# A change to a kernel

A Trainium2 kernel in raw Bass. Each change is traced through the code before it is run; then its result is given, and at the end why.

## The inputs

From the reference program:

~~~python
kernel_name = 'mk_flamingo_gated_d1_seqx_r4_3d3011'
~~~

The reference program's inputs, by name, type and shape:

~~~text
x: float32 [4, 512, 512]
ctx_1024: float32 [4, 512, 256]
g_xattn: float32 [1]
g_ffn: float32 [1]
L0_xattn_in_proj_w: float32 [512, 256]
L0_xattn_conv_w: float32 [512, 4]
L0_xattn_conv_b: float32 [512]
L0_xattn_x_proj_w: float32 [48, 512]
L0_xattn_dt_proj_w: float32 [512, 16]
L0_xattn_dt_proj_b: float32 [512]
L0_xattn_A_log: float32 [512, 16]
L0_xattn_D: float32 [512]
L0_ffn_Wr: float32 [32, 512]
L0_ffn_U: float32 [32, 512, 16]
L0_ffn_V: float32 [32, 16, 512]
L0_ffn_attr: float32 [32, 32]
L0_ffn_Wa: float32 [1, 32]
~~~

## The kernel

This version passes the check below. Parts that the changes do not touch are left out, as marked.

~~~python
from contextlib import ExitStack
import concourse.bass as bass
from concourse import mybir
ALU = mybir.AluOpType
ACT = mybir.ActivationFunctionType
F32 = mybir.dt.float32
I32 = mybir.dt.int32
U32 = mybir.dt.uint32
P = 128
Q = 4
EPS = 1e-5
GATE_EPS = 1e-8
RING = 12
DECAYS = 3
BANKS = 3
U_RING = 6
POOL_SETS = [[2, 5], [1, 3, 5, 7], [1, 3, 5, 7], [0, 2, 3, 5, 6]]
def flamingo(nc, x, ctx_t, g_xattn, g_ffn, in_w_t, conv_w, conv_b, x_w_t, dt_w_t, dt_b, a_log, d_skip,
             router_t, u_w, v_w, attr_t, attr_w, out):
    B, L, E = x.shape
    DM = ctx_t.shape[1]
    KD = DM // P
    DR = dt_w_t.shape[0]
    NS = a_log.shape[1]
    S = router_t.shape[1]
    R = u_w.shape[1] // S
    AD = attr_t.shape[0]
    TAPS = conv_w.shape[1]
    BROW = 32
    PAIRS = NS // 2
    TILES = B * Q
    BLOCKS = B * Q
    H = L // 2
    PHASE = [(b, k, 0, L) for b in range(B - 1) for k in range(Q)]
    PHASE += [(B - 1, k, c0, H) for c0 in (0, H) for k in range(Q)]
    F = len(PHASE)
    LAST = F - 1
    SPLIT = Q * (B - 1)
    EARLY = TILES - 2
    assert L == E == Q * P and S * R == Q * P and TAPS == 4 and NS == 16
    def rows_ready(T):
        return Q * (T // Q + 1) if T < EARLY else F
    def pool_pairs(b):
        return POOL_SETS[b]
    def pe_pairs(b):
        return [p for p in range(PAIRS) if p not in POOL_SETS[b]]
    def by_act(b, p):
        return b > 0 and p == pe_pairs(b)[-1]
    def on_pool(f, n):
        return n // 2 in POOL_SETS[PHASE[f][0]]
    def on_dve(f, n):
        return f == 0 and n < 2
    PE_TILES = [(f, n) for f in range(F) for n in range(NS) if not on_pool(f, n) and not on_dve(f, n)]
    POOL_TILES = [(f, p) for f in range(F) for p in pool_pairs(PHASE[f][0])]
    DIAGONALS = [(0, p) for p in pe_pairs(0)[1:] + [0]]
# ... lines 56 to 58 left out
    PE_LAST = dict(PE_TILES)
    def position(tile):
        return NS * tile[0] + tile[1]
    def first_phase(b):
        return PHASE.index((b, 0, 0, L if b + 1 < B else H))
    PAIRS_BY_DVE = [(LAST, 7)]
    PAIRS_BY_DVE += [(f, p) for f in range(SPLIT, F) for p in (1, 4)]
    PAIRS_BY_DVE += [(f, 1) for f in range(Q - 1, SPLIT)] + [(f, 5) for f in range(Q - 1, SPLIT, Q)]
    C_BY_DVE = [(f, n) for f in range(F) for n in range(NS) if (f, n // 2) in PAIRS_BY_DVE]
    C_BY_POOL = [(f, p) for f in range(F) for p in range(PAIRS) if (f, p) not in PAIRS_BY_DVE]
# ... lines 69 to 72 left out
    STATS = {}
    for T in range(EARLY):
        STATS.setdefault(rows_ready(T) + (0, 0, 1, 2)[T % Q] if rows_ready(T) < F else rows_ready(T), []).append(T)
    TURN = {}
    def pass_through(kind, i):
        TURN[kind, i] = len(TURN)
    pass_through("b", 0)
    pass_through("du", 0)
    for f in range(F):
        if f:
            pass_through("sz", f - 1)
        if f >= 6:
            pass_through("hug", f - 6)
        if PHASE[f][1] == Q - 1 and f < SPLIT:
            pass_through("b", f // Q + 1)
        if f < LAST:
            pass_through("du", f + 1)
        if Q <= f < EARLY + Q:
            pass_through("h", f - Q)
    for kind, i in [("sz", LAST), ("h", 14), ("h", 15), ("hug", 14), ("hug", 15)]:
        pass_through(kind, i)
    HELD = {11: [0, 1], 12: [2, 3], 13: [4, 5], 14: [6], 15: [7]}
    with ExitStack() as ctx:
        def sb(name, shape, dt=F32):
            return ctx.enter_context(nc.sbuf_tensor(name, shape, dt))
        def psum(name, shape):
            return ctx.enter_context(nc.psum_tensor(name, shape, F32))
        def sem(name):
            return ctx.enter_context(nc.semaphore(name))
        ident = sb("ident", [P, P])
        iota_i = sb("iota_i", [P, S], I32)
        iota_f = sb("iota_f", [P, S])
        eps_c = sb("eps_c", [P, Q])
        minus_half = sb("minus_half", [P, Q])
        minus_one = sb("minus_one", [P, Q])
        table = sb("table", [P, 1])
        a_neg = sb("a_neg", [P, Q, NS])
        cw = sb("cw", [P, Q, TAPS])
        cb = sb("cb", [P, Q])
        dsk = sb("dsk", [P, Q])
        w_small = sb("w_small", [P, Q, BROW + 2 * NS])
        w_in = sb("w_in", [P, KD, E])
        w_dt = sb("w_dt", [DR + 1, E])
        router = sb("router", [P, Q, S])
        u_sb = sb("u_sb", [P, Q, S * R])
        v_sb = sb("v_sb", [P, Q, E])
        wa_sb = sb("wa_sb", [AD, 1])
        aw = sb("aw", [P, S])
        gx = sb("gx", [P, 1])
        gf = sb("gf", [P, 1])
        xs = sb("xs", [P, 2, Q, L])
        cx = sb("cx", [P, KD, L])
        u = sb("u", [P, U_RING, L])
        vsp = sb("vsp", [P, L])
        xd = sb("xd", [BROW + 2 * NS, L])
        one_row = sb("one_row", [BROW + 2 * NS, 1])
# ... lines 129 to 140 left out
        zmv = sb("zmv", [P, Q, 2])
        zv = sb("zv", [P, 2, Q])
        zr = sb("zr", [P, 2, 2, Q])
        zh = sb("zh", [P, L])
# ... lines 145 to 165 left out
        bc_rows = nc.dram_tensor("bc_rows", [B * 2 * NS, L], F32).ap()
        p_s = [psum(f"p_s{i}", [P, L]) for i in range(BANKS)]
        p_y = psum("p_y", [P, Q, P])
        p_v = psum("p_v", [P, E])
# ... lines 170 to 179 left out
        s_x = [[sem(f"x_loaded{i}_{k}") for k in range(Q)] for i in range(2)]
# ... lines 181 to 184 left out
        po_k = sem("pool_constants")
# ... lines 186 to 189 left out
        pe_xd = sem("pe_small_projected")
        pe_dt = sem("pe_dt_projected")
        pe_turn = sem("pe_turned")
# ... lines 193 to 200 left out
        ac_xd = sem("act_small_copied")
# ... lines 202 to 204 left out
        ac_diag = sem("act_diagonals")
        ac_z = sem("act_z")
        ac_skip = sem("act_d_u")
        ac_pre = sem("act_residual_placed")
        ac_h = sem("act_h")
        ac_e = sem("act_exp_scores")
        ac_out = sem("act_out")
        ve_tap = sem("dve_taps")
        ve_dl = sem("dve_delta")
        ve_zs = sem("dve_z_statistics")
        ve_du = sem("dve_du")
        ve_dbu = sem("dve_dbu")
        ve_scan = sem("dve_scanned")
        ve_cs = sem("dve_c_times_state")
        ve_kept = sem("dve_state_kept")
        ve_x2 = sem("dve_gated_y_and_residual")
        ve_fs = sem("dve_residual_statistics")
        ve_top = sem("dve_top")
        ve_g = sem("dve_gates")
        ve_hug = sem("dve_gated_hu")
        po_diag = sem("pool_diagonals")
        po_dbu = sem("pool_dbu")
        po_du = sem("pool_du")
        po_carry = sem("pool_state_carried")
        po_cs = sem("pool_c_times_state")
        po_zs = sem("pool_z_scale")
        po_fs = sem("pool_f_scale")
        bank_open = [p_s[0], p_s[1], p_s[2], p_v, p_f]
        def conv_bank(q):
            return bank_open[q] if q < 5 else p_pr
        def conv_v(q):
            return x2[:, q // Q, q % Q, :] if q < 5 else vsp[:, :]
        def close_place(T, which):
            return c_bc[:, Q * which + T % Q, :]
        def h_of(T):
            return h[:, :] if T < EARLY else close_place(T, 0)
        def ht_of(T):
            return h_t[:, :, :] if T < EARLY else close_place(T, 1).rearrange("p (k m) -> p k m", m=P)
        def hug_of(T):
            return hug[:, :] if T < EARLY else close_place(T, 2)
        def hugt_of(T):
            return hug_t[:, :, :] if T < EARLY else close_place(T, 3).rearrange("p (k m) -> p k m", m=P)
        def ot_of(T):
            return ot[:, :] if T < EARLY else state[:, T % Q, :]
        p_y_rows = p_y[:, :, :].rearrange("p t m -> p (t m)")
        v_close = {14: p_f, 15: p_v}
        hu_close = {14: p_pr, 15: p_s[0]}
        sc_close = {14: p_s[1], 15: p_y_rows}
        turn_close = {15: p_s[2]}
        def v_bank(T):
            return v_close.get(T, p_v)
        def hu_bank(T):
            return hu_close.get(T, p_f)
        def last_bank(cols):
            return p_v if cols.start == 0 else p_pr
        def sc_bank(T):
            return sc_close.get(T, p_f)
        def turn_bank(kind, i):
            if kind in ("h", "hug") and i in turn_close:
                return turn_close[i][:, :].rearrange("p (t m) -> p t m", m=P)
            return p_tr
        def x2_of(T):
            return x2[:, T // Q % 2, T % Q, :]
        def slot(g):
            return state[:, g % RING, :]
        def diagonals_of(p):
            return pair_b[:, p, :].rearrange("p (n t m) -> p n t m", n=2, m=P)
        def rows_of_b(p):
            return pair_b[:, p, :].rearrange("p (n l) -> p n l", n=2)
        def broadcasts_of_b(b, p):
            return sum(p in pool_pairs(a) for a in range(b + 1)) + (p == 0)
        ZOPS = 4
        FOPS = 3
        GOPS = 9
        def wait_for_bank(eng, g):
            if g >= BANKS:
                tile = ((g - BANKS) // NS, (g - BANKS) % NS)
                if tile in kept_by_dve:
                    eng.wait_ge(ve_kept, kept_by_dve[tile] + 1)
                if tile in c_by_dve:
                    eng.wait_ge(ve_cs, c_by_dve[tile] + 1)
                else:
                    eng.wait_ge(ve_scan, g - BANKS + 1)
        def wait_for_du(eng, f):
            if f:
                eng.wait_ge(po_du, f)
            else:
                eng.wait_ge(ve_du, 1)
        block = ctx.enter_context(nc.Block())
        @block.sync
        def _(eng):
            def load_ctx(b):
                eng.dma_start(cx[:, :, :], ctx_t[b].rearrange("(k p) l -> p k l", p=P)).then_inc(s_cx, 16)
            def load_x(b, k):
                eng.dma_start(xs[:, b % 2, k, :], x[b, k * P:(k + 1) * P, :]).then_inc(s_x[b % 2][k], 16)
            def store_bc(b):
                eng.wait_ge(ac_xd, b + 1)
                eng.dma_start(bc_rows[b * 2 * NS:(b + 1) * 2 * NS, :], xd[BROW:BROW + 2 * NS, :]).then_inc(s_cst, 16)
                eng.wait_ge(s_cst, 16 * (b + 1))
            def broadcast(b, row, dest):
                rows = bc_rows[b * 2 * NS + row:b * 2 * NS + row + 2, :].rearrange("a l -> (a l)")
                return eng.dma_start(dest.rearrange("p a l -> p (a l)"), rows.partition_broadcast(P))
            def broadcast_b(b, p):
                if b:
                    before = first_phase(b) - 1
                    if p in pool_pairs(b - 1):
                        eng.wait_ge(po_dbu, by_pool[before, p] + 1)
                    else:
                        eng.wait_ge(pe_dbu, by_pe[before, 2 * p + 1] + 1)
                broadcast(b, 2 * p, rows_of_b(p)).then_inc(s_bbc[p], 16)
            def broadcast_c(b, p):
                if b:
                    before = first_phase(b) - 1
                    if (before, p) in c_by_pool:
                        eng.wait_ge(po_cs, c_by_pool[before, p] + 1)
                    else:
                        eng.wait_ge(ve_cs, c_by_dve[before, 2 * p + 1] + 1)
                broadcast(b, NS + 2 * p, c_bc[:, 2 * p:2 * p + 2, :]).then_inc(s_cbc[p], 16)
            def store_out(T):
                eng.wait_ge(ac_out, T + 1)
                if T < TILES - 1:
                    eng.dma_start(out_rows[T * P:(T + 1) * P, :], ot_of(T)).then_inc(s_out, 16)
                else:
                    eng.dma_start(out_rows[T * P:(T + 1) * P, 0:H], ot_of(T)[:, 0:H]).then_inc(s_out, 16)
                    eng.wait_ge(ac_out, T + 2)
                    eng.dma_start(out_rows[T * P:(T + 1) * P, H:E], ot_of(T)[:, H:E]).then_inc(s_out, 16)
            by_rows = in_w_t.rearrange("(k p) e -> p k e", p=P)
# ... lines 332 to 388 left out
                    for j in range(Q):
                        load_x(b + 1, j)
                if turning:
                    for p in range(4, PAIRS):
                        broadcast_c(b + 1, p)
            for T in range(EARLY, TILES):
                store_out(T)
            eng.wait_ge(s_out, 16 * (TILES + 1))
        @block.gpsimd
        def _(eng):
            eng.memset(w_small[:, :, DR:BROW], 0.0).then_inc(po_k, 1)
            eng.memset(ident[:, :], 0.0).then_inc(po_k, 1)
            eng.memset(one_row[:, :], 0.0).then_inc(po_k, 1)
            eng.memset(eps_c[:, :], EPS).then_inc(po_k, 1)
            eng.memset(minus_half[:, :], -0.5).then_inc(po_k, 1)
            eng.memset(minus_one[:, :], -1.0).then_inc(po_k, 1)
            eng.iota(iota_i[:, :], [[1, S]], base=0, channel_multiplier=0).then_inc(po_k, 1)
            eng.wait_ge(po_k, 7)
            eng.affine_select(out=ident[:, :], in_=ident[:, :], compare_op=ALU.not_equal, fill=1.0, base=0,
                              pattern=[[-1, P]], channel_multiplier=1).then_inc(po_k, 1)
            eng.affine_select(out=one_row[:, :], in_=one_row[:, :], compare_op=ALU.not_equal, fill=1.0, base=-DR,
                              pattern=[[0, 1]], channel_multiplier=1).then_inc(po_k, 1)
            def diagonals(b, i):
                p = pe_pairs(b)[i]
                if by_act(b, p):
                    return
                if (b, p) == (0, 0):
                    eng.wait_ge(ve_dbu, 2)
                if i == 0 or b == 0:
                    eng.wait_ge(ac_turn, TURN["b", b] + 1)
                if b:
                    before = first_phase(b) - 1
                    if p in pool_pairs(b - 1):
                        eng.wait_ge(po_dbu, by_pool[before, p] + 1)
                    else:
                        eng.wait_ge(pe_dbu, by_pe[before, 2 * p + 1] + 1)
                rows = b_t[:, 2 * p:2 * p + 2, :].rearrange("p n t -> p (n t)")
                eng.affine_select(out=diagonals_of(p).rearrange("p n t m -> p (n t) m"),
                                  in_=rows.unsqueeze(2).to_broadcast([P, 2 * Q, P]),
                                  compare_op=ALU.is_equal, fill=0.0, base=0, pattern=[[0, 2 * Q], [-1, P]],
                                  channel_multiplier=1).then_inc(po_diag, 1)
            def times_u(f):
                b, k, c0, w = PHASE[f]
                eng.wait_ge(ve_dl, f + 1)
                eng.wait_ge(pe_turn, TURN["du", f - 1] + 1)
                eng.wait_ge(po_dbu, by_pool[f, pool_pairs(b)[0]])
                if f == 1:
                    eng.wait_ge(ve_dbu, 2)
                eng.tensor_tensor(du[:, 0:w], delta[:, f % 2, 0:w], u[:, (Q * b + k) % U_RING, c0:c0 + w],
                                  ALU.mult).then_inc(po_du, 1)
            def times_b(f, p):
                b, k, c0, w = PHASE[f]
# ... lines 441 to 450 left out
                eng.tensor_tensor(dbu[:, i % 2, :, 0:w], du[:, 0:w].unsqueeze(1).to_broadcast([P, 2, w]),
                                  rows_of_b(p)[:, :, c0:c0 + w], ALU.mult).then_inc(po_dbu, 1)
            def times_c(f, p):
                b, k, c0, w = PHASE[f]
                if (f, p) not in c_by_pool:
                    return
                g = NS * f + 2 * p
                eng.wait_ge(ve_scan, g + 2)
                if k == 0:
                    eng.wait_ge(s_cbc[p], 16 * (b + 1))
                pair = state[:, g % RING:g % RING + 2, 0:w]
                if c0 + w < L:
                    eng.tensor_copy(carry[:, k, 2 * p:2 * p + 2], pair[:, :, w - 1]).then_inc(po_carry, 1)
                    eng.wait_ge(po_carry, kept_by_pool[f, p] + 1)
                eng.tensor_tensor(pair, pair, c_bc[:, 2 * p:2 * p + 2, c0:c0 + w], ALU.mult).then_inc(po_cs, 1)
            def scale_of_z(b):
                eng.wait_ge(ve_zs, 2 * Q * (b + 1))
                if b >= 2:
                    eng.wait_ge(ac_z, Q * (b - 1))
                eng.tensor_tensor(zv[:, 0, :], zmv[:, :, 1], eps_c[:, :], ALU.add).then_inc(po_zs, 1)
                eng.wait_ge(po_zs, ZOPS * b + 1)
                eng.tensor_tensor(zr[:, b % 2, 0, :], zv[:, 0, :], minus_half[:, :], ALU.pow).then_inc(po_zs, 1)
                eng.wait_ge(po_zs, ZOPS * b + 2)
                eng.tensor_tensor(zv[:, 1, :], zr[:, b % 2, 0, :], minus_one[:, :], ALU.mult).then_inc(po_zs, 1)
                eng.wait_ge(po_zs, ZOPS * b + 3)
                eng.tensor_tensor(zr[:, b % 2, 1, :], zmv[:, :, 0], zv[:, 1, :], ALU.mult).then_inc(po_zs, 1)
            def scale_of_f(T):
                i = T % Q
                eng.wait_ge(ve_fs, FOPS * T + 3)
                if T >= Q:
                    eng.wait_ge(ac_h, T - Q + 1)
                eng.tensor_tensor(fr[:, i, 0:1], fmv[:, i, 1:2], minus_half[:, 0:1], ALU.pow).then_inc(po_fs, 1)
                eng.wait_ge(po_fs, 2 * T + 1)
                eng.tensor_scalar(fr[:, i, 1:2], fmv[:, i, 0:1], fr[:, i, 0:1], -1.0, ALU.mult, ALU.mult).then_inc(po_fs, 1)
            scale_of_z(0)
            diagonals(0, 1)
            diagonals(0, 2)
            times_b(0, pool_pairs(0)[0])
            for i in range(3, len(pe_pairs(0))):
                diagonals(0, i)
            for f in range(F):
# ... lines 492 to 496 left out
                five = len(pairs) == 5
                next_first = f < LAST and (PHASE[f + 1][0] != b or many)
                times_c(f, 0)
                if f == 0:
# ... lines 501 to 550 left out
        def _(eng):
            def in_projection(q):
                b, e = q // Q, q % Q
                eng.wait_ge(s_cx, 16 * (b + 1))
                if q == 1:
                    eng.wait_ge(s_rest, 16)
                if q >= 5:
                    eng.wait_ge(ve_dl, q - 3)
                for k in range(KD):
                    mm = eng.matmul(conv_bank(q)[:, :], w_in[:, k, e * P:(e + 1) * P], cx[:, k, :],
                                    start=(k == 0), stop=(k == KD - 1))
                mm.then_inc(pe_in, 1)
            def small_projection(b, blocks):
                for k in blocks:
                    eng.wait_ge(ac_u, Q * b + Q if b else k + 1)
                    mm = eng.matmul(p_pr[0:BROW + 2 * NS, :], w_small[:, k, :], u[:, (Q * b + k) % U_RING, :],
                                    start=(k == 0), stop=(k == Q - 1))
                if Q - 1 in blocks:
                    mm.then_inc(pe_xd, 1)
            def dt_projection(f):
                b, e, c0, w = PHASE[f]
                eng.wait_ge(ac_xd, b + 1)
                if f:
                    eng.wait_ge(ve_dl, f)
                if f > 1:
                    eng.wait_ge(ve_tap, 3 * min(f + Q, BLOCKS))
                eng.matmul(p_pr[:, 0:w], w_dt[:, e * P:(e + 1) * P], xd[0:DR + 1, c0:c0 + w],
                           start=True, stop=True).then_inc(pe_dt, 1)
            def bank_free(kind, i):
                if kind in ("h", "hug") and i in turn_close:
                    if kind == "hug":
                        eng.wait_ge(ac_turn, TURN["h", i] + 1)
                    else:
                        eng.wait_ge(ve_scan, NS * F)
                elif kind == "hug" and i == EARLY:
                    eng.wait_ge(ac_turn, TURN["h", i] + 1)
                elif TURN[kind, i]:
                    eng.wait_ge(ac_turn, TURN[kind, i])
            def turn_b(b):
                eng.wait_ge(ac_xd, b + 1)
                bank_free("b", b)
                for t in range(Q):
                    mm = eng.transpose(p_tr[:, t, 0:NS], xd[BROW:BROW + NS, t * P:(t + 1) * P],
                                       ident[BROW:BROW + NS, BROW:BROW + NS])
                mm.then_inc(pe_turn, 1)
            def turn(kind, i, source, blocks=Q):
                bank_free(kind, i)
                for k in range(blocks):
                    mm = eng.transpose(turn_bank(kind, i)[:, k, :], source[:, k * P:(k + 1) * P], ident[:, :])
                mm.then_inc(pe_turn, 1)
            def turn_du(f):
                wait_for_du(eng, f)
                turn("du", f, du[:, :], PHASE[f][3] // P)
            def turn_sz(f):
                eng.wait_ge(ac_z, f + 1)
                turn("sz", f, zh[:, :], PHASE[f][3] // P)
            def turn_h(T):
                eng.wait_ge(ac_h, T + 1)
                turn("h", T, h_of(T))
            def turn_gated(T):
                eng.wait_ge(ve_hug, T + 1)
                turn("hug", T, hug_of(T))
            def make_dbu(f, n):
                b, k, c0, w = PHASE[f]
                g = NS * f + n
                if (f, n - 1) not in by_pe and (f, n - 2) not in by_pe:
                    eng.wait_ge(ac_turn, TURN["du", f] + 1)
                if b == 0 and n == 0:
                    eng.wait_ge(po_diag, DIAGONALS.index((0, 0)) + 1)
                elif by_act(b, n // 2):
# ... lines 621 to 629 left out
            def skip(f):
                eng.wait_ge(ac_skip, f + 1)
                if f:
                    eng.wait_ge(ve_x2, 2 * f)
                else:
                    eng.wait_ge(ac_k, 4)
                for t in range(PHASE[f][3] // P):
                    mm = eng.matmul(p_y[:, t, :], skipped[:, t * P:(t + 1) * P], ident[:, :], is_transpose=True,
                                    start=(t == 0), stop=False)
                mm.then_inc(pe_skip, 1)
            def add_y(f, n):
                if (f, n) in c_by_dve:
                    eng.wait_ge(ve_cs, c_by_dve[f, n] + 1)
                else:
                    eng.wait_ge(po_cs, c_by_pool[f, n // 2] + 1)
                blocks = PHASE[f][3] // P
                for t in range(blocks):
                    mm = eng.matmul(p_y[:, t, :], slot(NS * f + n)[:, t * P:(t + 1) * P], ident[:, :], is_transpose=True,
                                    start=False, stop=(n == NS - 1 and t == blocks - 1))
                mm.then_inc(pe_y, 1)
            def scores(T):
                eng.wait_ge(ac_turn, TURN["h", T] + 1)
                if T and T < EARLY:
                    eng.wait_ge(ve_hug, T)
                if T == EARLY:
                    eng.wait_ge(ve_scan, NS * F)
                if T > EARLY:
                    eng.wait_ge(ve_x2, 2 * F)
                for k in range(Q):
                    mm = eng.matmul(sc_bank(T)[:, 0:S], ht_of(T)[:, k, :], router[:, k, :], start=(k == 0), stop=(k == Q - 1))
                mm.then_inc(pe_sc, 1)
            def times_u_weights(T, blocks):
                if 0 in blocks:
                    if T < EARLY:
                        eng.wait_ge(ve_g, GOPS * (T + 1))
                    else:
                        eng.wait_ge(ve_hug, EARLY)
                        eng.wait_ge(ac_turn, TURN["h", T] + 1)
                for k in blocks:
                    mm = eng.matmul(hu_bank(T)[:, :], ht_of(T)[:, k, :], u_sb[:, k, :], start=(k == 0), stop=(k == Q - 1))
                if Q - 1 in blocks:
                    mm.then_inc(pe_hu, 1)
            def times_v(T, blocks):
                if 0 in blocks:
                    eng.wait_ge(ac_pre, T + 1)
                    eng.wait_ge(ac_turn, TURN["hug", T] + 1)
                for k in blocks:
                    mm = eng.matmul(v_bank(T)[:, :], hugt_of(T)[:, k, :], v_sb[:, k, :], start=False, stop=(k == Q - 1),
                                    skip_group_check=True)
                if Q - 1 in blocks:
                    mm.then_inc(pe_v, 1)
            def times_v_last(T, cols):
                eng.wait_ge(ac_pre, T + 1 if cols.start == 0 else T + 2)
                eng.wait_ge(ac_turn, TURN["hug", T] + 1)
                for k in range(Q):
                    mm = eng.matmul(last_bank(cols)[:, cols], hugt_of(T)[:, k, :], v_sb[:, k, cols], start=False,
                                    stop=(k == Q - 1), skip_group_check=True)
                mm.then_inc(pe_v, 1)
# ... lines 688 to 690 left out
            eng.wait_ge(s_second, 16 * 6)
            eng.wait_ge(po_k, 9)
            small_projection(0, range(Q))
            dt_projection(0)
# ... lines 695 to 774 left out
        def _(eng):
            def conv_first(q):
                eng.wait_ge(pe_in, q + 1)
                if q >= 5:
                    eng.wait_ge(ve_dl, q - 3)
                eng.activation(conv_v(q), conv_bank(q)[:, :], ACT.Identity, bias=cb[:, q % Q:q % Q + 1],
                               scale=cw[:, q % Q, TAPS - 1:TAPS]).then_inc(ac_cv, 1)
            def silu_u(q):
                eng.wait_ge(ve_tap, 3 * q + 3)
                if q >= U_RING:
                    eng.wait_ge(ac_skip, q - U_RING + 1)
                    eng.wait_ge(ve_dl, q - U_RING + 1)
                eng.activation(u[:, q % U_RING, :], conv_v(q), ACT.Silu).then_inc(ac_u, 1)
            def copy_small(b):
                eng.wait_ge(pe_xd, b + 1)
                if b:
                    eng.wait_ge(pe_dt, Q * b)
                    eng.wait_ge(s_cst, 16 * b)
                    eng.wait_ge(pe_turn, TURN["b", b - 1] + 1)
                eng.activation(xd[:, :], p_pr[0:BROW + 2 * NS, :], ACT.Identity, bias=one_row[:, :]).then_inc(ac_xd, 1)
            def softplus(f, part):
                w = PHASE[f][3]
                sp = vsp[:, 0:w]
# ... lines 798 to 804 left out
                elif part == 1:
                    eng.wait_ge(ac_sp, 3 * f + 1)
                    eng.activation(sp, sp, ACT.Exp, scale=-1.0).then_inc(ac_sp, 1)
                else:
                    eng.wait_ge(ac_sp, 3 * f + 2)
                    eng.activation(sp, sp, ACT.Ln, bias=1.0).then_inc(ac_sp, 1)
            def copy_turn(kind, i, dest, scale=1.0):
                eng.wait_ge(pe_turn, TURN[kind, i] + 1)
                blocks = PHASE[i][3] // P if kind in ("du", "sz") else Q
                bank = turn_bank(kind, i)
                eng.activation(dest, bank[:, :, 0:NS] if kind == "b" else bank[:, 0:blocks, :], ACT.Copy,
                               scale=scale).then_inc(ac_turn, 1)
            def copy_b(b):
                if b:
                    if b > 1:
                        eng.wait_ge(ac_diag, 2 * Q * (b - 1))
                    eng.wait_ge(po_diag, DIAGONALS.index((b, pe_pairs(b)[0])))
                copy_turn("b", b, b_t[:, :, :].rearrange("p n t -> p t n"))
            def copy_du(f):
                if f >= 2:
                    eng.wait_ge(pe_dbu, by_pe[f - 2, PE_LAST[f - 2]] + 1)
                copy_turn("du", f, du_t[:, f % 2, 0:PHASE[f][3] // P, :])
            def diagonals(b, part):
                p = pe_pairs(b)[-1]
                n = 2 * p + part // 2
                if part == 0:
                    before = first_phase(b) - 1
                    eng.wait_ge(ac_turn, TURN["b", b] + 1)
                    if p in pool_pairs(b - 1):
                        eng.wait_ge(po_dbu, by_pool[before, p] + 1)
                    else:
                        eng.wait_ge(pe_dbu, by_pe[before, 2 * p + 1] + 1)
                for t in range(part % 2 * 2, part % 2 * 2 + 2):
                    eng.activation(diagonals_of(p)[:, n % 2, t, :], ident[:, :], ACT.Copy,
                                   scale=b_t[:, n, t:t + 1]).then_inc(ac_diag, 1)
            def decay(f, n):
                b, k, c0, w = PHASE[f]
# ... lines 842 to 847 left out
                else:
# ... lines 849 to 851 left out
                    to = da[:, i % DECAYS, 0:w]
                eng.activation(to, delta[:, f % 2, 0:w], ACT.Exp, scale=a_neg[:, k, n:n + 1]).then_inc(ac_da, 1)
            def skip(f):
                b, k, c0, w = PHASE[f]
                if f:
                    eng.wait_ge(pe_skip, f)
                eng.activation(skipped[:, 0:w], u[:, (Q * b + k) % U_RING, c0:c0 + w], ACT.Copy,
                               scale=dsk[:, k:k + 1]).then_inc(ac_skip, 1)
            def silu_z(f):
                b, k, c0, w = PHASE[f]
                eng.wait_ge(po_zs, ZOPS * (b + 1))
                eng.wait_ge(s_x[b % 2][k], 16 * (b // 2 + 1))
                if f:
                    eng.wait_ge(pe_turn, TURN["sz", f - 1] + 1)
                eng.activation(zh[:, 0:w], xs[:, b % 2, k, c0:c0 + w], ACT.Silu, bias=zr[:, b % 2, 1, k:k + 1],
                               scale=zr[:, b % 2, 0, k:k + 1]).then_inc(ac_z, 1)
            def copy_sz(f):
                if f:
                    eng.wait_ge(ve_x2, 2 * f)
                eng.wait_ge(ac_k, 2)
                copy_turn("sz", f, sz_t[:, 0:PHASE[f][3] // P, :], gx[:, :])
            def normed(T):
                eng.wait_ge(po_fs, 2 * T + 2)
                if T and T < EARLY:
                    eng.wait_ge(pe_turn, TURN["h", T - 1] + 1)
                if T == EARLY:
                    eng.wait_ge(po_cs, len(C_BY_POOL))
                    eng.wait_ge(ve_cs, len(C_BY_DVE))
                eng.activation(h_of(T), x2_of(T), ACT.Identity, bias=fr[:, T % Q, 1:2],
                               scale=fr[:, T % Q, 0:1]).then_inc(ac_h, 1)
            def place_residual(T):
                if T < EARLY:
                    eng.wait_ge(ac_out, T)
                else:
                    eng.wait_ge(ve_x2, 2 * F)
                eng.activation(v_bank(T)[:, :], x2_of(T), ACT.Copy).then_inc(ac_pre, 1)
            def place_residual_last(T, cols):
                if cols.start == 0:
                    eng.wait_ge(ac_out, EARLY)
                else:
                    eng.wait_ge(ve_hug, EARLY + 1)
                eng.activation(last_bank(cols)[:, cols], x2_of(T)[:, cols], ACT.Copy).then_inc(ac_pre, 1)
            def copy_h(T):
                if T and T < EARLY:
                    eng.wait_ge(pe_hu, T)
                copy_turn("h", T, ht_of(T))
            def exp_scores(T):
                eng.wait_ge(ve_top, 3 * T + 3)
                if T >= Q:
                    eng.wait_ge(ve_g, GOPS * (T - Q + 1))
                eng.activation(sc_bank(T)[:, S:2 * S], sc_bank(T)[:, 0:S], ACT.Exp, bias=nmx[:, T % Q:T % Q + 1],
                               accum_out=z_sum[:, T % Q:T % Q + 1]).then_inc(ac_e, 1)
            def copy_gated(T):
                if T and T < EARLY:
                    eng.wait_ge(pe_v, T)
                copy_turn("hug", T, hugt_of(T))
            def copy_out(T):
                eng.wait_ge(pe_v, T + 1)
                if T and T < EARLY:
                    eng.wait_ge(s_out, 16 * T)
                if T == EARLY:
                    eng.wait_ge(pe_y, NS * F)
                eng.activation(ot_of(T), v_bank(T)[:, :], ACT.Copy).then_inc(ac_out, 1)
            def copy_out_last(T, cols):
                eng.wait_ge(pe_v, T + 1 if cols.start == 0 else T + 2)
                eng.activation(ot_of(T)[:, cols], last_bank(cols)[:, cols], ACT.Copy).then_inc(ac_out, 1)
            eng.wait_ge(po_k, 6)
            eng.activation(table[:, :], minus_half[:, 0:1], ACT.Silu)
            eng.wait_ge(s_conv, 32)
# ... lines 921 to 927 left out
            eng.wait_ge(s_w, 16 * 5)
            eng.activation(gx[:, :], gx[:, :], ACT.Tanh).then_inc(ac_k, 1)
            eng.activation(gf[:, :], gf[:, :], ACT.Tanh).then_inc(ac_k, 1)
            eng.wait_ge(po_k, 9)
            copy_small(0)
            softplus(0, 0)
# ... lines 934 to 937 left out
            for f in range(F):
# ... lines 939 to 942 left out
                for n in range(NS):
# ... lines 944 to 951 left out
                    if f == 0 and n == 4:
                        eng.wait_ge(pe_k, 1)
                        eng.activation(aw[:, :], p_y_rows[:, 0:S], ACT.Exp, scale=-1.0).then_inc(ac_k, 1)
                    if n == 0 and mid >= 0:
                        normed(mid)
                    if n == 2 and mid >= 0:
                        copy_h(mid)
                    if n == 3:
                        if f:
                            copy_sz(f - 1)
                        if tail >= 0 and f < LAST:
                            place_residual(tail)
                    if n == 5:
# ... lines 965 to 967 left out
                            copy_small(b + 1)
                    if n == 6 and mid >= 0:
                        exp_scores(mid)
                    ahead = 7 if turning else 6
                    if f < LAST and ahead <= n < ahead + 3:
                        softplus(f + 1, n - ahead)
                    if n == 9:
                        skip(f)
                    if n == 10:
                        if tail >= 0 and f < LAST:
                            copy_out(tail)
                        if turning:
                            copy_b(b + 1)
                    if n == 12 and f + 5 < BLOCKS:
                        conv_first(f + 5)
                    if n == 15:
                        if f < LAST:
                            copy_du(f + 1)
                        silu_z(f)
                        if f + 5 < BLOCKS:
                            silu_u(f + 5)
            copy_sz(LAST)
            place_residual(13)
            normed(14)
            copy_h(14)
            normed(15)
            copy_h(15)
            exp_scores(14)
            copy_out(13)
            place_residual(14)
            place_residual_last(15, slice(0, H))
            exp_scores(15)
            copy_gated(14)
            place_residual_last(15, slice(H, E))
# ... lines 1002 to 1006 left out
        def _(eng):
            def tap(q, s):
                if s == 1:
                    eng.wait_ge(ac_cv, q + 1)
                else:
                    eng.wait_ge(ve_tap, 3 * q + s - 1)
                eng.scalar_tensor_tensor(out=conv_v(q)[:, s:], in0=conv_bank(q)[:, 0:L - s],
                                         scalar=cw[:, q % Q, TAPS - 1 - s:TAPS - s], in1=conv_v(q)[:, s:],
                                         op0=ALU.mult, op1=ALU.add).then_inc(ve_tap, 1)
            def combine(f):
                w = PHASE[f][3]
                eng.wait_ge(ac_sp, 3 * f + 3)
                if f >= 2:
                    eng.wait_ge(ac_da, NS * (f - 1))
                    wait_for_du(eng, f - 2)
                eng.scalar_tensor_tensor(out=delta[:, f % 2, 0:w], in0=p_pr[:, 0:w], scalar=0.0, in1=vsp[:, 0:w],
                                         op0=ALU.max, op1=ALU.add).then_inc(ve_dl, 1)
            def z_statistics(q):
                b, k = q // Q, q % Q
                eng.wait_ge(s_x[b % 2][k], 16 * (b // 2 + 1))
                if q:
                    eng.wait_ge(ve_zs, 2 * q)
                eng.bn_stats(zst[:, :], xs[:, b % 2, k, :]).then_inc(ve_zs, 1)
                eng.wait_ge(ve_zs, 2 * q + 1)
                if b:
                    eng.wait_ge(po_zs, ZOPS * b)
                eng.bn_aggr(zmv[:, k, :], zst[:, :]).then_inc(ve_zs, 1)
            def scan(f, n):
                b, k, c0, w = PHASE[f]
# ... lines 1036 to 1054 left out
                if c0:
# ... lines 1056 to 1059 left out
                    first = carry[:, k, n:n + 1]
                eng.tensor_tensor_scan(scanned, decayed, added, first, ALU.mult, ALU.add).then_inc(ve_scan, 1)
            def first_dbu(n):
                if n == 0:
                    eng.wait_ge(s_bbc[0], 16)
                eng.tensor_tensor(dbu[:, 1, n, :], du[:, :], rows_of_b(0)[:, n, :], ALU.mult).then_inc(ve_dbu, 1)
            def times_c(f, n):
                b, k, c0, w = PHASE[f]
                g = NS * f + n
                eng.wait_ge(ve_scan, g + 1)
                if k == 0:
                    eng.wait_ge(s_cbc[n // 2], 16 * (b + 1))
                if g >= RING:
                    eng.wait_ge(pe_y, g - RING + 1)
                scanned = p_s[g % BANKS][:, 0:w]
                if (f, n) in kept_by_dve:
                    eng.tensor_copy(carry[:, k, n:n + 1], scanned[:, w - 1:w]).then_inc(ve_kept, 1)
                eng.tensor_tensor(slot(g)[:, 0:w], scanned, c_bc[:, n, c0:c0 + w], ALU.mult).then_inc(ve_cs, 1)
            def gate_y(f, part):
                b, k, c0, w = PHASE[f]
                cols, rows, blocks = slice(k * P, (k + 1) * P), slice(c0 // P, (c0 + w) // P), slice(0, w // P)
                if part == 0:
                    eng.wait_ge(pe_y, NS * (f + 1))
                    eng.wait_ge(ac_turn, TURN["sz", f] + 1)
                    eng.tensor_tensor(p_y[:, blocks, :], p_y[:, blocks, :], sz_t[:, blocks, :], ALU.mult).then_inc(ve_x2, 1)
                else:
                    eng.wait_ge(ve_x2, 2 * f + 1)
                    if b >= 2:
                        eng.wait_ge(ac_pre, Q * (b - 1))
                    if k == 0:
                        for j in range(Q):
                            eng.wait_ge(s_x[b % 2][j], 16 * (b // 2 + 1))
                    eng.tensor_tensor(x2[:, b % 2, rows, cols], p_y[:, blocks, :], xs[:, b % 2, rows, cols],
                                      ALU.add).then_inc(ve_x2, 1)
            def f_statistics(T, part):
                i = T % Q
                if part == 0:
                    eng.wait_ge(ve_x2, 2 * rows_ready(T))
                    eng.bn_stats(fst[:, i, :], x2_of(T)).then_inc(ve_fs, 1)
                elif part == 1:
                    eng.wait_ge(ve_fs, FOPS * T + 1)
                    if T >= Q:
                        eng.wait_ge(po_fs, 2 * (T - Q) + 2)
                    eng.bn_aggr(fmv[:, i, :], fst[:, i, :]).then_inc(ve_fs, 1)
                else:
                    eng.wait_ge(ve_fs, FOPS * T + 2)
                    eng.tensor_scalar(fmv[:, i, 1:2], fmv[:, i, 1:2], EPS, None, ALU.add).then_inc(ve_fs, 1)
            def best_two(T, part):
                sc = sc_bank(T)[:, 0:S]
                i = T % Q
                if part == 0:
                    eng.wait_ge(pe_sc, T + 1)
                    eng.max(top[:, i, :], sc).then_inc(ve_top, 1)
                else:
                    eng.wait_ge(ve_top, 3 * T + 1)
                    if T >= Q:
                        eng.wait_ge(ac_e, T - Q + 1)
                    eng.tensor_scalar(nmx[:, i:i + 1], top[:, i, 0:1], -1.0, None, ALU.mult).then_inc(ve_top, 1)
                    eng.max_index(top_i[:, i, :], top[:, i, :], sc).then_inc(ve_top, 1)
            def gates(T, part):
                i = T % Q
                bank, a = sc_bank(T), ga[:, i, :]
                ex, e1, em = bank[:, S:2 * S], bank[:, 2 * S:3 * S], bank[:, 3 * S:4 * S]
                made = lambda n: eng.wait_ge(ve_g, GOPS * T + n)
                if part == 0:
                    eng.wait_ge(ac_e, T + 1)
                    eng.wait_ge(ve_top, 3 * T + 3)
                    eng.scalar_tensor_tensor(out=e1, in0=iota_f[:, :], scalar=top_i[:, i, 0:1], in1=ex,
                                             op0=ALU.is_equal, op1=ALU.mult).then_inc(ve_g, 1)
                    eng.scalar_tensor_tensor(out=e2[:, i, :], in0=iota_f[:, :], scalar=top_i[:, i, 1:2], in1=ex,
                                             op0=ALU.is_equal, op1=ALU.mult).then_inc(ve_g, 1)
                elif part == 1:
                    made(2)
                    eng.scalar_tensor_tensor(out=em, in0=e1, scalar=1.0, in1=e2[:, i, :], op0=ALU.mult,
                                             op1=ALU.add, accum_out=a[:, 0:1]).then_inc(ve_g, 1)
                elif part == 2:
                    made(3)
                    eng.tensor_scalar(a[:, 1:2], z_sum[:, i:i + 1], GATE_EPS, a[:, 0:1], ALU.mult, ALU.add).then_inc(ve_g, 1)
                    eng.scalar_tensor_tensor(out=gsc[:, i, :], in0=em, scalar=1.0, in1=aw[:, :], op0=ALU.mult,
                                             op1=ALU.mult, accum_out=a[:, 3:4]).then_inc(ve_g, 1)
                    made(4)
                    eng.reciprocal(a[:, 2:3], a[:, 1:2]).then_inc(ve_g, 1)
                elif part == 3:
                    made(6)
                    eng.tensor_scalar(a[:, 4:5], a[:, 3:4], a[:, 2:3], 0.2, ALU.mult, ALU.mult).then_inc(ve_g, 1)
                elif part == 4:
                    made(7)
                    eng.tensor_scalar(a[:, 5:6], a[:, 4:5], 0.9, a[:, 2:3], ALU.add, ALU.mult).then_inc(ve_g, 1)
                else:
                    made(8)
                    eng.tensor_scalar(gw[:, i, :], em, a[:, 5:6], gf[:, :], ALU.mult, ALU.mult).then_inc(ve_g, 1)
            def gate_hu(T):
                eng.wait_ge(pe_hu, T + 1)
                eng.wait_ge(ve_g, GOPS * (T + 1))
                if T and T < EARLY:
                    eng.wait_ge(pe_turn, TURN["hug", T - 1] + 1)
                if T == 0:
                    eng.wait_ge(pe_k, 1)
                eng.tensor_tensor(hug_of(T).rearrange("p (s r) -> p s r", r=R),
                                  hu_bank(T)[:, :].rearrange("p (s r) -> p s r", r=R),
                                  gw[:, T % Q, :].unsqueeze(2).to_broadcast([P, S, R]), ALU.mult).then_inc(ve_hug, 1)
            eng.wait_ge(s_conv, 32)
            def taps(q):
                for s in range(1, TAPS):
                    tap(q, s)
# ... lines 1165 to 1167 left out
            eng.tensor_copy(wa_wide, wa_sb[:, :].to_broadcast([AD, P])).then_inc(ve_k, 1)
            eng.wait_ge(po_k, 9)
            eng.tensor_copy(iota_f[:, :], iota_i[:, :])
            eng.wait_ge(ac_k, 1)
            eng.tensor_scalar(a_neg[:, :, :], a_neg[:, :, :], -1.0, None, ALU.mult).then_inc(ve_k, 1)
            for q in range(Q):
                z_statistics(q)
            combine(0)
            eng.wait_ge(ve_dl, 1)
            eng.tensor_tensor(du[:, :], delta[:, 0, :], u[:, 0, :], ALU.mult).then_inc(ve_du, 1)
            eng.wait_ge(ve_du, 1)
            first_dbu(0)
            first_dbu(1)
            for f in range(F):
                mid = f - 5 if f - 5 < EARLY else -1
                for n in range(NS):
# ... lines 1184 to 1186 left out
                    if f == 0 and n == 7:
                        eng.wait_ge(ac_k, 4)
                        eng.tensor_scalar(aw[:, :], aw[:, :], 1.0, None, ALU.add).then_inc(ve_k, 1)
                        eng.wait_ge(ve_k, 3)
                        eng.reciprocal(aw[:, :], aw[:, :]).then_inc(ve_k, 1)
# ... lines 1192 to 1220 left out
                    if n == 11:
                        if stats:
                            f_statistics(stats[0], 2)
                        if f + 5 < BLOCKS:
                            tap(f + 5, 2)
                    if n == 12 and f + 5 < BLOCKS:
                        tap(f + 5, 3)
                    if n == 13:
                        if mid >= 0:
                            gate_hu(mid)
                        for T in stats[1:]:
                            f_statistics(T, 0)
                    if n == 14:
                        for T in stats[1:]:
                            f_statistics(T, 1)
                        for T in stats[1:]:
                            f_statistics(T, 2)
                    if (f, n) in c_by_dve:
                        times_c(f, n)
            gate_y(LAST, 0)
            gate_y(LAST, 1)
            for part in range(3):
                f_statistics(14, part)
            f_statistics(15, 0)
            f_statistics(15, 1)
            f_statistics(15, 2)
            for part in range(2):
                best_two(14, part)
            for part in range(6):
                gates(14, part)
            for part in range(2):
                best_two(15, part)
            gate_hu(14)
            for part in range(6):
                gates(15, part)
            gate_hu(15)
def kernel(**inputs):
# ... lines 1258 to 1284 left out
    for name, a in arrays.items():
        a = _np.ascontiguousarray(a)
        maps[f"in_{name}"] = a
        args.append(nc.dram_tensor(f"in_{name}", a.shape, _mybir.dt.from_np(a.dtype), kind="ExternalInput").ap())
    args.append(nc.dram_tensor("out_0", given["x"].shape, _mybir.dt.float32, kind="ExternalOutput").ap())
# ... lines 1290 to 1293 left out
~~~

## The check

Each version is built for the chip and then run in the instruction-level simulator with its race detector on. The run must end, and the outputs must be finite and agree with the reference within bounds. A version can fail by a data race, a semaphore race, a deadlock, NaN or inf, wrong values, a read of memory that it has not written, or a refusal by the build. The simulator fills memory that was never written with NaN and refuses most reads of bytes that still belong to an earlier tile.

## Change 1, to the kernel above

~~~diff
--- before.py
+++ after.py
@@ -104,6 +104,8 @@
         iota_f = sb("iota_f", [P, S])
         eps_c = sb("eps_c", [P, Q])
         minus_half = sb("minus_half", [P, Q])
+        half = sb("half", [P, Q])
+        one = sb("one", [P, Q])
         minus_one = sb("minus_one", [P, Q])
         table = sb("table", [P, 1])
         a_neg = sb("a_neg", [P, Q, NS])
@@ -217,6 +219,7 @@
         ve_scan = sem("dve_scanned")
         ve_cs = sem("dve_c_times_state")
         ve_kept = sem("dve_state_kept")
+        ve_sz = sem("dve_silu_z")
         ve_x2 = sem("dve_gated_y_and_residual")
         ve_fs = sem("dve_residual_statistics")
         ve_top = sem("dve_top")
@@ -273,7 +276,7 @@
             return pair_b[:, p, :].rearrange("p (n l) -> p n l", n=2)
         def broadcasts_of_b(b, p):
             return sum(p in pool_pairs(a) for a in range(b + 1)) + (p == 0)
-        ZOPS = 4
+        ZOPS = 5
         FOPS = 3
         GOPS = 9
         def wait_for_bank(eng, g):
@@ -401,13 +404,16 @@
             eng.memset(one_row[:, :], 0.0).then_inc(po_k, 1)
             eng.memset(eps_c[:, :], EPS).then_inc(po_k, 1)
             eng.memset(minus_half[:, :], -0.5).then_inc(po_k, 1)
-            eng.memset(minus_one[:, :], -1.0).then_inc(po_k, 1)
+            eng.memset(half[:, :], 0.5).then_inc(po_k, 1)
             eng.iota(iota_i[:, :], [[1, S]], base=0, channel_multiplier=0).then_inc(po_k, 1)
             eng.wait_ge(po_k, 7)
             eng.affine_select(out=ident[:, :], in_=ident[:, :], compare_op=ALU.not_equal, fill=1.0, base=0,
                               pattern=[[-1, P]], channel_multiplier=1).then_inc(po_k, 1)
             eng.affine_select(out=one_row[:, :], in_=one_row[:, :], compare_op=ALU.not_equal, fill=1.0, base=-DR,
                               pattern=[[0, 1]], channel_multiplier=1).then_inc(po_k, 1)
+            eng.memset(one[:, :], 1.0).then_inc(po_k, 1)
+            eng.memset(minus_one[:, :], -1.0).then_inc(po_k, 1)
+            eng.wait_ge(po_k, 11)
             def diagonals(b, i):
                 p = pe_pairs(b)[i]
                 if by_act(b, p):
@@ -469,11 +475,13 @@
                     eng.wait_ge(ac_z, Q * (b - 1))
                 eng.tensor_tensor(zv[:, 0, :], zmv[:, :, 1], eps_c[:, :], ALU.add).then_inc(po_zs, 1)
                 eng.wait_ge(po_zs, ZOPS * b + 1)
-                eng.tensor_tensor(zr[:, b % 2, 0, :], zv[:, 0, :], minus_half[:, :], ALU.pow).then_inc(po_zs, 1)
+                eng.tensor_tensor(zv[:, 1, :], zv[:, 0, :], minus_half[:, :], ALU.pow).then_inc(po_zs, 1)
                 eng.wait_ge(po_zs, ZOPS * b + 2)
-                eng.tensor_tensor(zv[:, 1, :], zr[:, b % 2, 0, :], minus_one[:, :], ALU.mult).then_inc(po_zs, 1)
-                eng.wait_ge(po_zs, ZOPS * b + 3)
-                eng.tensor_tensor(zr[:, b % 2, 1, :], zmv[:, :, 0], zv[:, 1, :], ALU.mult).then_inc(po_zs, 1)
+                plus, minus = (one, minus_one) if b + 1 < B else (half, minus_half)
+                eng.tensor_tensor(zr[:, b % 2, 0, :], zv[:, 1, :], plus[:, :], ALU.mult).then_inc(po_zs, 1)
+                eng.tensor_tensor(zv[:, 0, :], zv[:, 1, :], minus[:, :], ALU.mult).then_inc(po_zs, 1)
+                eng.wait_ge(po_zs, ZOPS * b + 4)
+                eng.tensor_tensor(zr[:, b % 2, 1, :], zmv[:, :, 0], zv[:, 0, :], ALU.mult).then_inc(po_zs, 1)
             def scale_of_f(T):
                 i = T % Q
                 eng.wait_ge(ve_fs, FOPS * T + 3)
@@ -602,7 +610,10 @@
                 wait_for_du(eng, f)
                 turn("du", f, du[:, :], PHASE[f][3] // P)
             def turn_sz(f):
-                eng.wait_ge(ac_z, f + 1)
+                if f < SPLIT:
+                    eng.wait_ge(ac_z, f + 1)
+                else:
+                    eng.wait_ge(ve_sz, f - SPLIT + 1)
                 turn("sz", f, zh[:, :], PHASE[f][3] // P)
             def turn_h(T):
                 eng.wait_ge(ac_h, T + 1)
@@ -865,6 +876,21 @@
                     eng.wait_ge(pe_turn, TURN["sz", f - 1] + 1)
                 eng.activation(zh[:, 0:w], xs[:, b % 2, k, c0:c0 + w], ACT.Silu, bias=zr[:, b % 2, 1, k:k + 1],
                                scale=zr[:, b % 2, 0, k:k + 1]).then_inc(ac_z, 1)
+            def z_part(f, part):
+                b, k, c0, w = PHASE[f]
+                source = xs[:, b % 2, k, c0:c0 + w]
+                if part == 0:
+                    eng.wait_ge(po_zs, ZOPS * (b + 1))
+                    eng.wait_ge(s_x[b % 2][k], 16 * (b // 2 + 1))
+                    if f:
+                        eng.wait_ge(pe_turn, TURN["sz", f - 1] + 1)
+                    eng.activation(zh[:, 0:w], source, ACT.Identity, bias=zr[:, b % 2, 1, k:k + 1],
+                                   scale=zr[:, b % 2, 0, k:k + 1]).then_inc(ac_z, 1)
+                else:
+                    if f >= 6:
+                        eng.wait_ge(ac_out, f - 5 if f < LAST else f - 6)
+                    eng.activation(p_v[:, 0:w], source, ACT.Tanh, bias=zr[:, b % 2, 1, k:k + 1],
+                                   scale=zr[:, b % 2, 0, k:k + 1]).then_inc(ac_z, 1)
             def copy_sz(f):
                 if f:
                     eng.wait_ge(ve_x2, 2 * f)
@@ -881,7 +907,9 @@
                                scale=fr[:, T % Q, 0:1]).then_inc(ac_h, 1)
             def place_residual(T):
                 if T < EARLY:
-                    eng.wait_ge(ac_out, T)
+                    f = T + 6 if T + 7 < F else F
+                    if f > SPLIT:
+                        eng.wait_ge(ve_sz, f - SPLIT)
                 else:
                     eng.wait_ge(ve_x2, 2 * F)
                 eng.activation(v_bank(T)[:, :], x2_of(T), ACT.Copy).then_inc(ac_pre, 1)
@@ -980,10 +1008,15 @@
                             copy_b(b + 1)
                     if n == 12 and f + 5 < BLOCKS:
                         conv_first(f + 5)
+                    if n == 13 and f >= SPLIT:
+                        z_part(f, 0)
+                    if n == 14 and f >= SPLIT:
+                        z_part(f, 1)
                     if n == 15:
                         if f < LAST:
                             copy_du(f + 1)
-                        silu_z(f)
+                        if f < SPLIT:
+                            silu_z(f)
                         if f + 5 < BLOCKS:
                             silu_u(f + 5)
             copy_sz(LAST)
@@ -1075,6 +1108,11 @@
                 if (f, n) in kept_by_dve:
                     eng.tensor_copy(carry[:, k, n:n + 1], scanned[:, w - 1:w]).then_inc(ve_kept, 1)
                 eng.tensor_tensor(slot(g)[:, 0:w], scanned, c_bc[:, n, c0:c0 + w], ALU.mult).then_inc(ve_cs, 1)
+            def silu_z(f):
+                w = PHASE[f][3]
+                eng.wait_ge(ac_z, SPLIT + 2 * (f - SPLIT) + 2)
+                eng.scalar_tensor_tensor(out=zh[:, 0:w], in0=p_v[:, 0:w], scalar=1.0, in1=zh[:, 0:w], op0=ALU.add,
+                                         op1=ALU.mult).then_inc(ve_sz, 1)
             def gate_y(f, part):
                 b, k, c0, w = PHASE[f]
                 cols, rows, blocks = slice(k * P, (k + 1) * P), slice(c0 // P, (c0 + w) // P), slice(0, w // P)
@@ -1233,6 +1271,8 @@
                     if n == 14:
                         for T in stats[1:]:
                             f_statistics(T, 1)
+                        if f >= SPLIT:
+                            silu_z(f)
                         for T in stats[1:]:
                             f_statistics(T, 2)
                     if (f, n) in c_by_dve:
~~~

### Trace

1. The diff in order, with B=4, Q=4, L=512, H=256, F=20, LAST=19, SPLIT=12, EARLY=14.
 - New SBUF tiles `half`, `one`, each [128,4] fp32 (32 bytes per partition in all).
 - New semaphore `ve_sz`. `ZOPS` goes from 4 to 5.
 - Pool constants: the sixth memset is now `half`. `one` and `minus_one` come after the affine_selects, followed by `wait_ge(po_k, 11)`.
 - `scale_of_z`: five operations over `zv`, `zr`, `zmv`.
 - `turn_sz`: waits `ve_sz` for f ≥ 12.
 - ACT `z_part`: part 0 writes `zh`, part 1 writes Tanh into bank `p_v`; both increment `ac_z`.
 - `place_residual`: its `ac_out` wait is replaced by a `ve_sz` wait.
 - ACT loop: `z_part` at n=13 and n=14 for f ≥ 12, `silu_z` only for f < 12.
 - DVE `silu_z(f)` reads `p_v` and `zh`, writes `zh`; called at n=14.

2. Constants. Is anything read before it is written? The order is w_small 1, ident 2, one_row 3, eps_c 4, minus_half 5, half 6, iota 7, selects 8 and 9, one 10, minus_one 11. ACT's first table activation waits for 6 and reads `minus_half`, which is the fifth. PE, ACT and DVE wait for 9 for ident, one_row and iota_i. In the printed lines `one`, `minus_one` and `half` are read only in `scale_of_z`, which comes after the Pool wait for 11. Each has a writer ahead of its reader.

3. `scale_of_z(b)`, b=0. Operation 1 writes zv0. Wait 1. Operation 2 reads zv0 and writes zv1 = rstd. Wait 2. Operation 3 writes zr0 = rstd·plus. Operation 4 reads zv1 and writes zv0; its old reader, operation 2, is covered by wait 2. Wait 4. Operation 5 writes zr1 = mean·zv0. The total is 5, equal to `ZOPS`. For b=1, operation 1 overwrites zv0, which operation 5 of b=0 reads. Pool first waits `ve_zs` 16, and DVE's `bn_aggr` for b=1 waited `po_zs` 5, so that read is over. For b=3 the waits are 16, 17 and 19, total 20, and `z_part` waits `ZOPS * 4` = 20. The overwrite of zr[1] at b=3 waits `ac_z` 8, which phases 4 to 7 supply, still one increment each.

4. Arithmetic for b=3: plus = 0.5 and minus = -0.5, so `zh` = z/2 and `p_v` = tanh(z/2). DVE computes (tanh(z/2) + 1)·z/2 = z·sigmoid(z), which is silu(z). For b<3 plus = 1 and minus = -1, giving the old values. Phases 12 to 19 all have b=3, so the factor and the path switch together.

5. Counts of `ac_z`. f=0..11 give 12. f=12 gives 13 and 14, and DVE waits 12+0+2 = 14. f=15 gives 20, waited as 12+6+2. f=19 gives 28, waited as 28. `ve_sz` reaches f-11, and `turn_sz(f)` waits `f - SPLIT + 1`: 1 for f=12, 8 for f=19. The transpose therefore reads the finished product. `turn_sz(11)` still waits `ac_z` 12, which is `silu_z(11)`.

6. Is `zh` overwritten too early? `z_part(f, 0)` waits `pe_turn` at `TURN["sz", f - 1] + 1`. For f ≥ 13 that transpose followed DVE's `silu_z(f-1)` through `ve_sz`, and at f=12 it followed ACT's `silu_z(11)` through `ac_z`. Both the PE read and the DVE access are thus ahead of the new write. Width is 256 and `turn_sz` reads two blocks, inside what was written.

7. `p_v` before the Tanh write. Phase f has tail T=f-6, consistent with `place_residual(13)` standing after the loop. At f=12, tail 6: residual at n=3, `copy_out(6)` at n=10 makes `ac_out` 7, and `z_part(12, 1)` waits f-5 = 7. At f=18 the wait is 13, made by `copy_out(12)`. At f=19 there is no copy_out in the loop and the wait is f-6 = 13. Since `copy_out(T)` waits `pe_v` T+1, PE's writes are over too. The previous DVE read of `p_v` matters at f=19, where no residual intervenes: part 0 waits for turn sz 18, which waited `ve_sz` 7. No engine is left in the bank.

8. `p_v` after the DVE read. `place_residual(7)` runs in f=13 and waits `ve_sz` 1. T=12 gives T+7=19<20, f=18, wait 6, meaning silu_z through phase 17. T=13 gives f=F=20, wait 8, meaning `silu_z(19)`. `place_residual_last(15, 0:H)` waits `ac_out` 14, later still.

9. The removed wait `ac_out, T` for T=1..6, where the new branch waits for nothing. Can the residual overtake `copy_out(T-1)` on ACT? In phase f=T+6 at n=3, `copy_sz(f - 1)` comes first and waits `pe_turn` for sz f-1. PE did that transpose after `ac_z` ≥ f, incremented by `silu_z(f-1)` at n=15, behind `copy_out(T-1)` at n=10. The Trainium skill's PSUM page calls ScalarE's queue strict FIFO, and the increment fires on completion of the later activation, so the copy is over. At f=12, T=6, this still goes through `silu_z(11)`. T=0 had a wait for 0 before, so nothing was lost.
 For T ≥ 7, `z_part(f-1, 1)` waited for the same copy explicitly.

10. Accumulation state of `p_v`. `times_v` uses start=False onto ACT-written data. By the skill's PSUM page ScalarE and VectorE writes neither set nor clear the written bits, so Tanh in columns 0:256 leaves the bits as matmuls left them. The residual rewrites all the columns that each group adds to, before that group. No stale tanh can be added.

11. Operand legality. Tanh writes fp32 to PSUM from ACT. DVE takes one PSUM input, `p_v`, one SBUF input, `zh`, and writes `zh` element for element in place. The page's limit of one PSUM tensor input holds.

12. Deadlock. DVE at n=14 of f waits for ACT's n=14. ACT's waits in part 0 are on turn sz f-1, already awaited by `copy_sz(f-1)` at n=3, on `s_x`, and on `po_zs`. Part 1 waits for its own `copy_out` from n=10. The conv waits at n=12 do not occur for f ≥ 12. `decay` and `scan` are partly left out, so how far ACT's decays run ahead of the scans is not shown. What is visible adds no ACT wait on a DVE action after n=14. In the other direction, PE's `turn_sz(f)` needs DVE at n=14 of f, and TURN puts sz f after du f+1 and at the start of phase f+1. `copy_sz(f)` is at n=3 of f+1. `place_residual(T)` in phase f waits for DVE's n=14 of f-1, which does not depend on ACT's phase f. No cycle appears in these lines.

13. DVE neighbours. `f_statistics(T, 1)` and `(T, 2)` around `silu_z` use `fst`, `fmv` and `ve_fs`, untouched by it. The part 2 wait is unchanged.

14. Weighing. The riskiest access is the Tanh write into `p_v` amid the residual groups. It is closed in front by the `ac_out` wait and the sz transpose wait, behind by `ve_sz` in `place_residual`. The dropped `ac_out` wait is closed by `copy_sz(f - 1)`. The unseen lead of the decays is the remaining doubt, a possible hang. The forecast is a pass.

Verdict before the run: it passes the check (chance of passing: 87 in 100).

### Result

The version passed the check. It also gave the right result on a Trainium2 chip.

## Why change 1 passed

A near version failed with a data race:

~~~text
RaceCondition: Single-core race (core 0)
READ(one_row) without proper synchronization with prior op WRITE(one_row) which is Pool instruction #16, but this READ is only synchronized with Pool instructions through #14.
Prior Instruction I-241 :  PL TensorScalarAffineSelect out=[dt.float32@one_row_set:[[1, 64], [1, 1]]] in=[R[Pool_val_1065353216_242], dt.float32@one_row_set:[[1, 64], [1, 1]]] base=-16 pattern=[[0, 1]] channel_multiplier=1 compare_op=AluOpType.not_equal fill_value=nan  update:S[pool_constants]++1
[cut]
~~~

From that version to this one:

~~~diff
--- before.py
+++ after.py
@@ -406,12 +406,13 @@
             eng.memset(minus_half[:, :], -0.5).then_inc(po_k, 1)
             eng.memset(half[:, :], 0.5).then_inc(po_k, 1)
-            eng.memset(one[:, :], 1.0).then_inc(po_k, 1)
-            eng.memset(minus_one[:, :], -1.0).then_inc(po_k, 1)
             eng.iota(iota_i[:, :], [[1, S]], base=0, channel_multiplier=0).then_inc(po_k, 1)
-            eng.wait_ge(po_k, 9)
+            eng.wait_ge(po_k, 7)
             eng.affine_select(out=ident[:, :], in_=ident[:, :], compare_op=ALU.not_equal, fill=1.0, base=0,
                               pattern=[[-1, P]], channel_multiplier=1).then_inc(po_k, 1)
             eng.affine_select(out=one_row[:, :], in_=one_row[:, :], compare_op=ALU.not_equal, fill=1.0, base=-DR,
                               pattern=[[0, 1]], channel_multiplier=1).then_inc(po_k, 1)
+            eng.memset(one[:, :], 1.0).then_inc(po_k, 1)
+            eng.memset(minus_one[:, :], -1.0).then_inc(po_k, 1)
+            eng.wait_ge(po_k, 11)
             def diagonals(b, i):
                 p = pe_pairs(b)[i]
~~~

The place that could most easily break is the count on `po_k`. The consumers outside Pool keep fixed thresholds: ACT and DVE each have `eng.wait_ge(po_k, 9)`, and so does PE, before reading `ident`, `one_row` or `iota_i`. A threshold below the total names the same set of finished instructions only while the same increments come first.

In this version seven increments (six memsets and the iota) come first, the two `affine_select` calls make 8 and 9, and `one` and `minus_one` make 10 and 11. So 9 still covers `one_row`, and Pool's own `eng.wait_ge(po_k, 11)` precedes `scale_of_z`, which reads both of these tiles.

The near version put both memsets before the iota. The iota was then increment 9 and the selects 10 and 11, so a wait for 9 covered neither select. The message says this: the READ of `one_row` is synchronized through Pool instruction #14, while the select that writes it is #16. The reader is likely ACT's `copy_small(0)`, with `bias=one_row[:, :]`; the message does not name it. The deciding rule, that an added increment must not push a needed one past an old threshold, comes from the code and the message.

The trace in hindsight. The forecast was right. Step 2 decided it: it numbers the increments, puts the selects at 8 and 9 and checks them against the waits for 6, 9 and 11. Recounted, these agree, as do 20 for `po_zs`, 28 for `ac_z`, 8 for `ve_sz`, and the `ac_out` waits of 7 and 13. Step 12 rested on the left-out parts of `decay` and `scan`; the pass settles the hang doubt in the simulator, and the correct run on the chip settles it for that run. The closing step ranked the Tanh write into `p_v` as riskiest, while the near failure lay in the constants of step 2, which that step closes properly.

To carry over. When compute instructions of one engine that increment a semaphore only that engine raises are added, number all its increments in issue order and check that each existing wait on every engine still covers the writes its reader needs.
